# A change to a kernel

A Trainium2 kernel in raw Bass. Each change is traced through the code before it is run; then its result is given, and at the end why.

## The inputs

From the reference program:

~~~python
kernel_name = 'mk_vit_tower_d1_tok_img2048_r4_af148f'
~~~

The reference program's inputs, by name, type and shape:

~~~text
x: float32 [8, 256, 64, 2]
L0_tok_log_dt: float32 [256]
L0_tok_log_w_real: float32 [256, 64]
L0_tok_w_imag: float32 [256, 64]
L0_attn_w_q: float32 [512, 2048]
L0_attn_w_k: float32 [512, 512]
L0_attn_w_v: float32 [512, 512]
L0_attn_w_o: float32 [2048, 512]
L0_ffn_select_weight: float32 [8, 512, 8]
L0_ffn_select_mean_diff: float32 [8, 512]
L0_ffn_imp_center: float32 [8]
L0_ffn_imp_slope: float32 [8]
L0_ffn_lora_update: float32 [8, 512, 8]
L0_ffn_lora_degen: float32 [8, 512, 8]
L0_ffn_bias_w: float32 [8, 512]
L0_ffn_debias_w: float32 [8, 512]
~~~

## The kernel

This version passes the check below. Parts that the changes do not touch are left out, as marked.

~~~python
from contextlib import ExitStack
import numpy as np
import concourse.bass as bass
from concourse import mybir
F32 = mybir.dt.float32
F32R = mybir.dt.float32r
I32 = mybir.dt.int32
ALU = mybir.AluOpType
ACT = mybir.ActivationFunctionType
AX = mybir.AxisListType
P = 128
NB = 8
S = 256
D = 512
NS = 64
NH, NKV, HD = 16, 4, 128
NG = NKV
QH = NH // NKV
KC = D // P
TT = S // P
WC = HD + 2 * HD + QH * HD
# ... lines 22 to 26 left out
NQ = 16
QH8 = P // NQ
# ... lines 29 to 53 left out
NCK = KC + QH
# ... lines 55 to 69 left out
def steps(engine, body, unrolled=()):
# ... lines 71 to 77 left out
def w_width(g):
    return WC if g % 2 == 0 else WC - HD
def key_bank(g, b):
    return 7 if g % 2 == 0 or (isinstance(b, int) and b == 0) else 0
# ... lines 82 to 93 left out
def tower(nc, mix_c, mix_s, log_dt, log_wr, w_im, w_qkv, w_o, w_gate, w_gmul, w_upd, centers, slopes, consts, out):
    v_dram = nc.dram_tensor("later_v", [NB, P, S], F32, kind="Internal").ap()
    x_dram = nc.dram_tensor("mixed", [S, NB, D], F32, kind="Internal").ap()
    top = ExitStack()
    with top:
        def sem(name):
            return top.enter_context(nc.semaphore(name))
# ... lines 101 to 103 left out
        banks = [quad[:, k, :] for k in range(4)]
# ... lines 105 to 114 left out
        wk = sb("w_hi", [P, KC, WC], F32R)
        wl = sb("w_lo", [P, KC, WC], F32R)
# ... lines 117 to 202 left out
        xt_h = sb("xt_hi", [P, NB, KC, S], F32R)
        xt_l = sb("xt_lo", [P, NB, KC, S], F32R)
# ... lines 205 to 233 left out
        def raw_slot(n):
            if n < NCK:
                return n % 2 + (4 if 2 <= n < KC else 0)
            return (n - NCK) % 4
        def raw_chunk(n):
            width = w_width(n // NCK) if n % NCK < KC else D
            k = raw_slot(n)
            if k >= 4:
# ... lines 242 to 251 stand in the diff
            return n + 1 - sum(dve_splits(m) for m in range(n + 1))
        def raw_parts(n):
            return 2 if n % NCK < KC and n // NCK % 2 == 0 else 1
        def raw_turn(n):
            return sum(raw_parts(m) for m in range(n + 1) if raw_slot(m) == raw_slot(n))
        cst_in, par_in, mix_in, gate_in = sem("cst_in"), sem("par_in"), sem("mix_in"), sem("gate_in")
        raw_in = [sem(f"raw_in{k}") for k in range(6)]
        w_hi, w_lo, w_lo_dve = sem("w_hi_done"), sem("w_lo_done"), sem("w_lo_dve_done")
        chain, nrm_parts, nrm_sum = sem("dve_chain"), sem("nrm_parts"), sem("nrm_sum")
        mag_ready, ang_ready, trig_ready = sem("mag_ready"), sem("angles_ready"), sem("trig_ready")
        abs_done, v_done, u_done, rot_done = sem("abs_done"), sem("v_table"), sem("u_table"), sem("rotated_v")
        level_two, wim_in, d_poles, pa_pool, pool_prod, p_mag, p_prod, pa_done, pb_done = (
            sem("level_two"), sem("wim_in"), sem("d_of_poles"), sem("pa_of_pool"), sem("pool_products"), sem("p_times_mag"), sem("p_products"), sem("pa_ready"), sem("pb_ready"))
        left_ready, t2_done = sem("left_ready"), sem("t2_done")
# ... lines 266 to 272 stand in the diff
            sem("early_var"), sem("early_pool"), sem("early_rstd"), sem("early_xn"), sem("early_xt"), sem("early_hi"),
            sem("early_lo"), sem("x_early"))
        pw_done, cw_mm, cw_done = sem("pw_done"), sem("cw_mm"), sem("cw_done")
        ln_st, ln_var, ln_pool, ln_rstd, xn_ready = (
            sem("ln_stats"), sem("ln_var"), sem("ln_pool"), sem("ln_rstd"), sem("xn_ready"))
        xt_ready, xt_hi, xt_lo = sem("xt_ready"), sem("xt_hi_done"), sem("xt_lo_done")
        proj, swapped, kq_cos, rot_sin, kq_rot, kq_hi, kq_lo = (
            sem("proj_ready"), sem("swapped"), sem("kq_cos"), sem("rot_sin"), sem("kq_rotated"), sem("kq_hi_done"),
            sem("kq_lo_done"))
        s_ready, s_masked, p_exp, r_ready, p_norm = (
            sem("scores_ready"), sem("scores_masked"), sem("p_exp"), sem("rinv_ready"), sem("p_norm"))
        tr_ready, pt_hi, pt_lo = sem("tr_ready"), sem("pt_hi_done"), sem("pt_lo_done")
        v_ready, v_hi, v_lo = sem("v_ready"), sem("v_hi_done"), sem("v_lo_done")
        v_next_done, v_stored, v_loaded, ffn_in = sem("v_next_done"), sem("v_stored"), sem("v_loaded"), sem("ffn_in")
        pv_ready, ot_hi, ot_lo = sem("pv_ready"), sem("ot_hi_done"), sem("ot_lo_done")
        o_ready, x_added = sem("o_ready"), sem("x_added")
        f_ready, f_read, gate, e_ready, m_ready = (
            sem("f_ready"), sem("f_read"), sem("gate_chain"), sem("gate_exp"), sem("m_ready"))
        xn_scaled, xn_added, x7_added = sem("xn_scaled"), sem("xn_added"), sem("last_xn_added")
        mt_ready, mt_done, d_ready, out_ready, stored = (
            sem("mt_ready"), sem("mt_done"), sem("d_ready"), sem("out_ready"), sem("stored"))
        block = top.enter_context(nc.Block())
        def half_rows(hh):
            return slice(hh * NS, (hh + 1) * NS)
        def tokens_of(hh, t):
            first = hh * P + t * NS
            return slice(first, first + NS)
        def store_half(engine, bb, t, hh):
            engine.dma_start(out[bb, tokens_of(hh, t), :], x[half_rows(hh), t, bb, :]).then_inc(stored, 16)
        def columns_of(tile, t):
            return tile.rearrange("p (hh t c) -> p t hh c", hh=2, t=TT)[:, t]
        def columns_of_pair(tile, q, t):
            return tile[:, 0, 2 * q:2 * q + 2, :].rearrange("p k (hh t c) -> p k t hh c", hh=2, t=TT)[:, :, t]
        def pair_of(bank):
            return banks[bank][:, 0:S].rearrange("p (k hh c) -> p k hh c", k=2, hh=2)
        def by_rows(tile, j):
            return tile[:].rearrange("p t h (hh c) -> p (h hh) t c", hh=2)[:, 4 * j:4 * j + 4]
# ... lines 310 to 315 left out
        def wait_apart(engine, signal, value, slot):
            engine.wait_ge(signal, value)
            if signal in (ln_var, early_var, r_ready, gate):
                nc.gpsimd.tensor_tensor(spare[:, slot:slot + 1], cst[0:1, 0:1], cst[0:1, 0:1], ALU.add)
            else:
                nc.vector.tensor_copy(spare[:, slot:slot + 1], cst[0:1, 0:1])
        @block.sync
        def _(sp):
            sp.dma_start(lg[:, 0, :], log_dt.rearrange("(hh h) -> hh h", hh=2).unsqueeze(1).to_broadcast(
                [2, NS, P])).then_inc(par_in, 16)
            sp.dma_start(wim[:], w_im).then_inc(wim_in, 16)
            sp.dma_start(cst[:], consts).then_inc(cst_in, 16)
            def load_raw(n):
                g, k = divmod(n, NCK)
                before = [m for m in range(n) if raw_slot(m) == raw_slot(n)]
                if before:
                    wait_split(sp, before[-1])
                elif n >= NCK:
                    sp.wait_ge(xt_ready, 2 * NB)
                if k < KC:
                    sp.dma_start(raw_chunk(n)[:, 0:WC - HD], w_qkv[g, k]).then_inc(raw_in[raw_slot(n)], 16)
                    if g % 2 == 0:
                        sp.dma_start(raw_chunk(n)[:, WC - HD:WC], w_qkv[g + 1, k, :, HD:2 * HD]).then_inc(
                            raw_in[raw_slot(n)], 16)
                else:
                    sp.dma_start(raw_chunk(n), w_o[g, k - KC]).then_inc(raw_in[raw_slot(n)], 16)
            for n in range(KC):
                load_raw(n)
            for hh in range(2):
                rows, cols = slice(hh * NS, (hh + 1) * NS), slice(hh * P, (hh + 1) * P)
                sp.dma_start(cre[rows].rearrange("p q e -> p (q e)"),
                             mix_c[0:NS, cols, :].rearrange("p h c -> p (h c)")).then_inc(mix_in, 16)
                for r in range(2):
                    sp.dma_start(cim[rows, :, r, :],
                                 mix_s[0:NS, cols, :].rearrange("p (q h) c -> p q (h c)", q=NQ)).then_inc(mix_in, 16)
            sp.dma_start(fw_mix[:], w_gate).then_inc(gate_in, 16)
            sp.dma_start(dbs[:], w_gmul).then_inc(gate_in, 16)
            sp.dma_start(ctr[:], centers.unsqueeze(0).to_broadcast([P, NE])).then_inc(gate_in, 16)
            sp.dma_start(slp[:], slopes.unsqueeze(0).to_broadcast([P, NE])).then_inc(gate_in, 16)
            rows = x_dram.rearrange("(hh q m t) c (a j) -> q hh (t c a) m j", hh=2, q=NQ, t=2, j=64)
            def store_mixed(q, s, evacuated):
# ... lines 357 to 362 stand in the diff
            with sp.Fori(0, NQ // 4) as it:
                for s in range(2):
                    store_mixed(it * 2 + s, s, it * 2 + (s + 1))
# ... lines 366 to 383 stand in the diff
            def store_v(g, b):
                sp.wait_ge(v_next_done, (g // 2) * NB + b + 1)
                sp.dma_start(v_dram[b], later).then_inc(v_stored, 16)
            def load_v(g, b):
                sp.wait_ge(v_stored, 16 * (g // 2 + 1) * NB)
                if b:
                    sp.wait_ge(v_lo, g * NB + b)
                sp.dma_start(later, v_dram[b]).then_inc(v_loaded, 16)
            def load_ffn():
                wait_split(sp, NCK * NG - QH)
                sp.dma_start(fw[:], w_gate).then_inc(ffn_in, 16)
                wait_split(sp, NCK * NG - QH + 1)
                sp.dma_start(dw[:], w_upd).then_inc(ffn_in, 16)
# ... lines 397 to 406 left out
            load_raws(KC + 2, NCK)
            store_v(0, 1)
            load_raws(NCK, NCK + 2)
            store_vs(0, 2, NB - 2)
            load_raws(NCK + 2, NCK + KC)
            store_vs(0, NB - 2, NB)
            load_v(1, 0)
            load_raws(NCK + KC, 2 * NCK)
            load_vs(1, 1, 3)
            load_raws(2 * NCK, 2 * NCK + KC)
            load_vs(1, 3, NB)
            load_raws(2 * NCK + KC, 3 * NCK)
            store_vs(2, 0, 2)
            load_raws(3 * NCK, 3 * NCK + KC)
            store_vs(2, 2, NB)
            load_v(3, 0)
            load_raws(3 * NCK + KC, 4 * NCK)
# ... lines 424 to 426 left out
            def store_tile(bb, t, counted, halves=range(2)):
                sp.wait_ge(out_ready, counted)
                for hh in halves:
                    store_half(sp, bb, t, hh)
            with sp.Fori(0, NB - 3) as bb:
# ... lines 432 to 435 left out
            for k, bb in enumerate((NB - 1, NB - 2)):
                for t in range(TT):
                    store_tile(bb, t, 2 * (NB - 2 + k) + t + 1, (0,))
            sp.wait_ge(stored, 16 * 2 * NB * TT)
        @block.gpsimd
        def _(pool):
            def split_lo(n):
                k = n % NCK
                pool.wait_ge(w_hi, n + 1)
                if k < KC:
                    hi, lo = wk[:, k, 0:w_width(n // NCK)], wl[:, k, 0:w_width(n // NCK)]
                else:
                    hi, lo = woh[:, k - KC, :], wol[:, k - KC, :]
                nc.gpsimd.tensor_tensor(lo, raw_chunk(n), hi.bitcast(F32), ALU.subtract).then_inc(w_lo, 1)
            def chunk(q, s):
                grid = lambda t: t.rearrange("p r h (c a) -> p (r h) c a", c=NB)
                nc.gpsimd.tensor_tensor(
                    grid(g2[s][:]),
                    cim[:, q].rearrange("p r (h c) -> p (r h) c", c=NB).unsqueeze(3).to_broadcast([P, 2 * QH8, NB, LE]),
                    pb[:, q].rearrange("p r (h a) -> p (r h) a", a=LE).unsqueeze(2).to_broadcast([P, 2 * QH8, NB, LE]),
                    ALU.mult)
                nc.gpsimd.tensor_tensor(
                    grid(g1[s][:, 1:2]),
                    cre[:, q].rearrange("p (h c) -> p h c", c=NB).unsqueeze(3).to_broadcast([P, QH8, NB, LE]),
                    pa[:, q, 1].rearrange("p (h a) -> p h a", a=LE).unsqueeze(2).to_broadcast([P, QH8, NB, LE]),
# ... lines 461 to 480 left out
            nc.gpsimd.tensor_tensor(flat_level(ang[:, 2]), flat_level(ang[:, 0]), flat_level(rnd[:, 2]),
                                    ALU.subtract).then_inc(ang_ready, 1)
# ... lines 483 to 485 left out
            for k in range(2):
                qs = slice(k * HALF_Q, (k + 1) * HALF_Q)
                m = mag[:, 2].rearrange("p (q h) e -> p q (h e)", q=NQ)[:, qs].unsqueeze(2).to_broadcast(
                    [P, HALF_Q, 2, 64])
                nc.gpsimd.tensor_tensor(ptab[:, qs], ptab[:, qs], m, ALU.mult).then_inc(p_mag, 1)
            def per_pole(t):
                return t[:, HALF_Q * QH8:].rearrange("p (q h) -> p q h", q=HALF_Q).unsqueeze(3).to_broadcast(
                    [P, HALF_Q, QH8, LE])
            second = slice(HALF_Q, NQ)
            grid = lambda t: t.rearrange("p q (h e) -> p q h e", h=QH8)
# ... lines 496 to 504 left out
            for hh in range(2):
                if hh:
                    pool.wait_ge(pb_done, 2)
                with pool.Fori(hh * NQ // 4 or 1, (hh + 1) * NQ // 4) as it:
                    for s in range(2):
                        pool.wait_ge(mixed, it * 2 + (s - 1))
                        chunk(it * 2 + s, s)
            pool.wait_ge(pw_done, KC)
            def early_norm():
                mv, rstd = norm_set(0)["mv"], norm_set(0)["rstd"]
                wait_apart(pool, early_var, 1, 8)
# ... lines 516 to 525 stand in the diff
                nc.gpsimd.tensor_tensor(rstd[:, 1:2], mv[:, 1, 1:2], cst[:, C_EPS:C_EPS + 1], ALU.add).then_inc(ln_pool, 1)
                pool.wait_ge(ln_pool, 1)
                nc.gpsimd.tensor_tensor(rstd[:, 1:2], rstd[:, 1:2], cst[:, C_POW:C_POW + 1], ALU.pow).then_inc(ln_rstd, 1)
            def norm(m):
                rstd = norm_set(m)["rstd"]
                pool.wait_ge(ln_var, m + 1)
                nc.gpsimd.tensor_tensor(rstd, norm_set(m)["mv"][:, :, 1], cst[:, C_EPS:C_EPS + TT], ALU.add).then_inc(ln_pool, 1)
                pool.wait_ge(ln_pool, m + 1)
                nc.gpsimd.tensor_tensor(rstd, rstd, cst[:, C_POW:C_POW + TT], ALU.pow).then_inc(ln_rstd, 1)
            def rotate_sin(s, j):
                view, table, _, _ = rope_view(j)
                pool.wait_ge(swapped, s * 3 + (j + 1))
                nc.gpsimd.tensor_tensor(view(sw), view(sw), table(sinT), ALU.mult).then_inc(rot_sin, 1)
            def kq_rest(s, j):
                _, _, part, flat = rope_view(j)
                pool.wait_ge(kq_hi, s * 3 + (j + 1))
                nc.gpsimd.tensor_tensor(flat(kl), part(kq), flat(kh).bitcast(F32), ALU.subtract).then_inc(kq_lo, 1)
            def rotate(s):
                for j in range(3):
                    rotate_sin(s, j)
# ... lines 546 to 553 stand in the diff
            norm(2)
            rotate_sin(0, 2)
            def add_normed(bb):
                mem = norm_set(NB + bb)
                normed = mem["xn"]
                wait_apart(pool, gate, bb * GATE + GATE, 8)
# ... lines 560 to 565 left out
            def normalise_probs(i):
                for j in range(QH):
                    if j % 2 == 0:
                        wait_apart(pool, r_ready, i * 2 + (j // 2 + 1), 6 + j // 2)
                    for t, cols in ((0, slice(0, P)), (1, slice(P, 3 * P))):
                        last = nc.gpsimd.tensor_scalar(sm[:, j, cols], sm[:, j, cols], rinv[:, 2 * j + t:2 * j + t + 1],
                                                       1.0, ALU.mult, ALU.mult)
                    last.then_inc(p_norm, 1)
            def step(g, b, at):
# ... lines 575 to 583 left out
                if g < NG - 1 and at == NB - 2:
                    for k in range(KC):
                        if not dve_splits((g + 1) * NCK + k):
                            split_lo((g + 1) * NCK + k)
                if at == 0:
                    for k in range(KC, NCK):
                        split_lo(g * NCK + k)
            rotate_sin(1, 0)
            for n in (KC, KC + 1):
                split_lo(n)
# ... lines 594 to 600 left out
            for k in range(KC + 2, NCK):
                split_lo(k)
# ... lines 603 to 625 left out
        def _(act):
            def split_hi(n):
                k = n % NCK
                act.wait_ge(raw_in[raw_slot(n)], 16 * raw_turn(n))
                dst = wk[:, k, 0:w_width(n // NCK)] if k < KC else woh[:, k - KC, :]
                nc.scalar.activation(dst, raw_chunk(n), ACT.Copy).then_inc(w_hi, 1)
# ... lines 632 to 679 left out
            def evacuate(n, s):
                for hh in range(2):
                    last = nc.scalar.activation(st[s][:, hh, :, :].rearrange("p m j -> p (m j)"),
                                                banks[2 * s + hh][:, 0:4 * 64], ACT.Copy)
# ... lines 684 to 698 left out
            for lo, hi in ((1, TURN_AT), (TURN_AT, NQ // 2 - 1)):
                if lo == TURN_AT:
                    turn_p(1)
                with act.Fori(lo, hi) as it:
                    for s in range(2):
# ... lines 704 to 708 left out
                        act.wait_ge(xd_out[s], it * 32)
                        evacuate(it * 2 + s, s)
            for s in range(2):
                act.wait_ge(mixed, NQ - 1 + s)
                act.wait_ge(xd_out[s], (NQ // 2 - 1) * 32)
                evacuate(NQ - 2 + s, s)
            act.wait_ge(cw_mm, 1)
            nc.scalar.activation(cw[:], banks[7][:, 0:FC], ACT.Copy).then_inc(cw_done, 1)
            nc.scalar.activation(rinv[:, 0:1], cst[:, 0:1], ACT.Exp)
            def xt_half(q, t, bank):
                return nc.scalar.activation(columns_of_pair(xt_h, q, t), pair_of(bank), ACT.Copy)
            for q in range(2):
                act.wait_ge(early_xt, q + 1)
                xt_half(q, 0, 5 + q).then_inc(early_hi, 1)
            def xt1(b):
                for q in range(2):
                    act.wait_ge(xt_ready, b * 2 + (q + 1))
                    nc.scalar.activation(xt_h[:, b, 2 * q:2 * q + 2, :].rearrange("p k s -> p (k s)"),
                                         banks[5 + q][:], ACT.Copy).then_inc(xt_hi, 1)
            def xt2(bb, first_bank=5):
                for q in range(2):
                    act.wait_ge(xt_ready, bb * 2 + (2 * NB + q + 1))
                    nc.scalar.activation(xnt[:, 2 * q:2 * q + 2, :].rearrange("p k s -> p (k s)"),
                                         banks[first_bank + q][:], ACT.Copy).then_inc(xt_hi, 1)
            def swap(s, parts=range(3), keys=7):
                for j in parts:
                    view, _, _, _ = rope_view(j)
                    act.wait_ge(proj, s * 3 + (j + 1))
# ... lines 737 to 741 left out
            def round_kq(s, parts=range(3)):
                for j in parts:
                    _, _, part, flat = rope_view(j)
# ... lines 745 to 755 left out
            def keep_next_v(g, b):
                if g % 2 == 0:
                    act.wait_ge(v_ready, b + ((g // 2) * NB + 1))
                    if g or not isinstance(b, int) or b:
                        act.wait_ge(v_stored, b * 16 + 16 * (g // 2) * NB)
                    if g and isinstance(b, int) and b == 0:
                        act.wait_ge(v_lo, g * NB)
                    nc.scalar.activation(v_next[:], v_of(1), ACT.Copy).then_inc(v_next_done, 1)
            for q in range(2):
                act.wait_ge(xt_ready, q + 1)
                xt_half(q, 1, (7, 3)[q]).then_inc(xt_hi, 1)
            swap(0, range(2))
            xt1(1)
            round_kq(0, (0,))
            split_hi(KC)
            swap(0, (2,))
            round_kq(0, (1,))
            split_hi(KC + 1)
            round_kq(0, (2,))
            round_v(0, 0)
# ... lines 776 to 784 left out
            def exponents(i):
                for j in range(QH):
                    act.wait_ge(s_masked, i * 4 + (j + 1))
                    for t, cols in ((0, slice(0, P)), (1, slice(P, 3 * P))):
                        n = 2 * j + t
                        last = nc.scalar.activation(sm[:, j, cols], sm[:, j, cols], ACT.Exp, scale=-1.0,
# ... lines 791 to 800 left out
            def step(g, b, at):
# ... lines 802 to 804 left out
                swap(i + 1, (0,), key_bank(*after))
# ... lines 806 to 815 left out
                if g < NG - 1 and at == NB - 2:
                    act.wait_ge(proj, (8 * (g + 1)) * 3)
                    for k in range(KC):
                        split_hi((g + 1) * NCK + k)
                if at == 0:
                    act.wait_ge(o_ready, 8 * g * 2)
                    for k in range(KC, NCK):
                        split_hi(g * NCK + k)
# ... lines 824 to 839 left out
            for k in range(KC + 2, NCK):
# ... lines 841 to 858 left out
            for t in range(TT):
                act.wait_ge(xt_ready, 2 * (2 * NB - 1) + t + 1)
                nc.scalar.activation(xnt[:, :, t * P:(t + 1) * P], banks[3 + t][:].rearrange("p (k s) -> p k s", k=KC),
                                     ACT.Copy).then_inc(xt_hi, 1)
# ... lines 863 to 873 left out
        def _(dve):
# ... lines 875 to 905 left out
            def reduce_angles(k, src):
                step = ROUND / LE ** k
                link(v.tensor_scalar(flat(rnd[:, k]), flat(src), step, step, ALU.add, ALU.subtract))
                v.tensor_tensor(flat(ang[:, k]), flat(src), flat(rnd[:, k]), ALU.subtract).then_inc(ang_ready, 1)
# ... lines 910 to 956 left out
            v.tensor_copy(d_first, dd[:, :, 0:HALF_Q * QH8]).then_inc(d_poles, 1)
# ... lines 958 to 1002 left out
            for lo, hi in ((1, TURN_AT), (TURN_AT, NQ // 2)):
# ... lines 1004 to 1026 left out
            def norm_stat(src, t):
                v.bn_stats(stats[:, t, :], src(t)).then_inc(ln_st, 1)
            def norm_collect(m):
                wait_apart(dve, ln_st, m * 2 + 2, 4)
                for t in range(TT):
                    last = v.bn_aggr(norm_set(m)["mv"][:, t, :], stats[:, t, :])
                last.then_inc(ln_var, 1)
            def norm_stats(src, m):
                for t in range(TT):
                    norm_stat(src, t)
                norm_collect(m)
            def norm_apply(src, m, second=False):
                mem = norm_set(m)
                dve.wait_ge(ln_rstd, m + 1)
                if second and isinstance(m, int) and m == NB:
                    wait_split(dve, NCK * NG - 1)
                elif second and mem is norm_sets[0]:
                    dve.wait_ge(xn_added, m * 2 - 2 * NB)
                if not isinstance(m, int) or m:
                    dve.wait_ge(xt_ready, m * 2)
                for t in range(TT):
                    last = v.tensor_scalar(mem["xn"][:, t, :], src(t), mem["mv"][:, t, 0:1], mem["rstd"][:, t:t + 1],
                                           ALU.subtract, ALU.mult)
                last.then_inc(xn_ready, 1)
            def tokens(b):
                return lambda t: x[:, t, b, :]
            def xt_rest(b):
                for q in range(2):
                    dve.wait_ge(xt_hi, b * 2 + (q + 1))
                    v.tensor_tensor(xt_l[:, b, 2 * q:2 * q + 2, :].rearrange("p k s -> p (k s)"), banks[5 + q][:],
                                    xt_h[:, b, 2 * q:2 * q + 2, :].rearrange("p k s -> p (k s)").bitcast(F32),
                                    ALU.subtract).then_inc(xt_lo, 1)
            def rope(s, j, keys=7):
                view, table, _, _ = rope_view(j)
# ... lines 1061 to 1063 left out
            def rope_add(s, j):
                view, _, _, _ = rope_view(j)
# ... lines 1066 to 1068 left out
            def v_rest(g, s):
                dve.wait_ge(v_hi, s + 1)
                v.tensor_tensor(vl[:], v_of(0) if g % 2 == 0 else v_next[:], vh[:].bitcast(F32),
                                ALU.subtract).then_inc(v_lo, 1)
            def half_apply(t):
                mem = norm_set(0)
                return v.tensor_scalar(mem["xn"][:, t, :], x[:, t, 0, :], mem["mv"][:, t, 0:1], mem["rstd"][:, t:t + 1],
                                       ALU.subtract, ALU.mult)
# ... lines 1077 to 1102 stand in the diff
                dve.wait_ge(kq_hi, s * 3 + (j + 1))
                v.tensor_tensor(flat(kl), part(kq), flat(kh).bitcast(F32), ALU.subtract).then_inc(kq_lo, 1)
            rope(0, 0)
            dve.wait_ge(x_third, 64)
            norm_stats(tokens(2), 2)
            rope(0, 1)
# ... lines 1109 to 1120 left out
            def gate_read(bb, bank=0):
                dve.wait_ge(cw_done, 1)
                dve.wait_ge(f_ready, bb + 1)
                read_gates(norm_set(NB + bb), banks[bank][:].rearrange("p (t c) -> p t c", t=TT), TT)
            def read_gates(mem, f, tiles):
                v.tensor_tensor(mem["gu"], f[:, :, 0:64], cw[:, 0:64].unsqueeze(1).to_broadcast([P, tiles, 64]), ALU.subtract)
                v.scalar_tensor_tensor(mem["score"], f[:, :, 64:72], -2.0,
                                       cw[:, 64:72].unsqueeze(1).to_broadcast([P, tiles, NE]), ALU.mult, ALU.add)
                v.tensor_tensor(mem["gm"], f[:, :, 72:FC], cw[:, 72:FC].unsqueeze(1).to_broadcast([P, tiles, 64]),
                                ALU.subtract).then_inc(f_read, 1)
# ... lines 1131 to 1138 left out
            def gate_scores(bb, mem=None, tiles=TT):
# ... lines 1140 to 1150 left out
                then(v.tensor_tensor(z, z, ctr[:].unsqueeze(1).to_broadcast([P, tiles, NE]), ALU.subtract))
# ... lines 1152 to 1160 left out
            def last_scores(bb, mem, f, tiles):
# ... lines 1162 to 1164 left out
                v.tensor_tensor(gu, f[:, :, 0:64], cw[:, 0:64].unsqueeze(1).to_broadcast([P, tiles, 64]), ALU.subtract)
# ... lines 1166 to 1174 left out
                then(v.tensor_tensor(z, z, ctr[:].unsqueeze(1).to_broadcast([P, tiles, NE]), ALU.subtract))
                then(v.tensor_tensor(z, z, slp[:].unsqueeze(1).to_broadcast([P, tiles, NE]), ALU.mult))
                assert n[0] == GATE_Z
                v.tensor_tensor(mem["gm"], f[:, :, 72:FC], cw[:, 72:FC].unsqueeze(1).to_broadcast([P, tiles, 64]),
                                ALU.subtract)
# ... lines 1180 to 1214 left out
            def attn_rest(i, j, first_bank=1):
                dve.wait_ge(ot_hi, i * 2 + (j + 1))
                v.tensor_tensor(by_rows(otl, j), natural(banks[first_bank + j]), by_rows(oth, j).bitcast(F32),
                                ALU.subtract).then_inc(ot_lo, 1)
            def masked_scores(i, first=False, v_group=None):
                for j in range(QH):
                    wait_apart(dve, s_ready, i * 4 + (j + 1), j)
                    for t, cols, m in ((0, slice(0, P), mask[:, P:2 * P]), (1, slice(P, 3 * P), mask)):
                        n = 2 * j + t
                        last = v.tensor_tensor_reduce(out=sm[:, j, cols], in0=banks[3 + j][:, cols], in1=m,
# ... lines 1225 to 1235 left out
            def probs_rest(i):
                for j in range(3):
                    dve.wait_ge(pt_hi, i * 3 + (j + 1))
                    v.tensor_tensor(ptl[:, j, :], banks[5 + j][:], pth[:, j, :].bitcast(F32),
                                    ALU.subtract).then_inc(pt_lo, 1)
            def step(g, b, at):
                i = b + 8 * g
                masked_scores(i, v_group=g)
                if needs_norm1(g, at):
                    norm_stats(tokens(b + 3), b + 3)
                if needs_ffn(g, at):
                    norm_apply(tokens(b - 2), b + (NB - 2), second=True)
                reciprocals(i)
                rope(i + 1, 0, key_bank(*step_after(g, b, at)))
# ... lines 1250 to 1259 left out
                rope(i + 1, 2)
                rope_add(i + 1, 2)
                probs_rest(i)
                if needs_norm1(g, at):
                    norm_apply(tokens(b + 3), b + 3)
                if needs_ffn(g, at):
# ... lines 1266 to 1276 stand in the diff
                    norm_stats(tokens(b - 1), b + (NB - 1))
                attn_rest(i, 0)
            masked_scores(0, True)
            reciprocals(0, (0,))
            v_rest(0, 0)
            norm_apply(tokens(2), 2)
# ... lines 1283 to 1291 left out
            dve.wait_ge(x_rest, 16 * 4 * 5)
            norm_stats(tokens(3), 3)
            norm_apply(tokens(3), 3)
# ... lines 1295 to 1299 left out
            norm_apply(tokens(NB - 3), 2 * NB - 3, second=True)
# ... lines 1301 to 1304 left out
            norm_stat(tokens(NB - 2), 0)
# ... lines 1306 to 1308 left out
            norm_stat(tokens(NB - 2), 1)
            norm_collect(2 * NB - 2)
            gate_read(NB - 3, 2)
            attn_rest(last, 0, 0)
            norm_apply(tokens(NB - 2), 2 * NB - 2, second=True)
# ... lines 1314 to 1316 left out
            def last_stats(t):
                dve.wait_ge(x_added, 2 * last + t + 1)
                norm_stat(tokens(NB - 1), t)
                wait_apart(dve, ln_st, 2 * (2 * NB - 1) + t + 1, 4)
                v.bn_aggr(norm_set(2 * NB - 1)["mv"][:, t, :], stats[:, t, :]).then_inc(tile_var, 1)
            def last_apply(t):
                mem = norm_set(2 * NB - 1)
                dve.wait_ge(tile_rstd, t + 1)
                v.tensor_scalar(mem["xn"][:, t, :], x[:, t, NB - 1, :], mem["mv"][:, t, 0:1], mem["rstd"][:, t:t + 1],
                                ALU.subtract, ALU.mult).then_inc(tile_xn, 1)
# ... lines 1327 to 1348 left out
        def _(pe):
            mmul = nc.tensor.matmul
            def split_product(dst, parts, start=True, stop=True):
                n = len(parts)
                for k, (lh, ll, rh, rl) in enumerate(parts):
                    mmul(dst, lh, rh, start=start and k == 0, stop=False, skip_group_check=True)
                    mmul(dst, ll, rh, start=False, stop=False, skip_group_check=True)
                    last = mmul(dst, lh, rl, start=False, stop=stop and k == n - 1, skip_group_check=True)
                return last
            def chunk(s):
                for m in range(QH8 // 2):
                    for k, (g, r) in enumerate(((g1, 0), (g1, 1), (g2, 0), (g2, 1))):
                        for t in range(2):
                            for hh in range(2):
                                rows = slice(hh * NS, (hh + 1) * NS)
                                last = mmul(banks[2 * s + hh][t * 64:(t + 1) * 64, m * 64:(m + 1) * 64],
                                            g[s][rows, r, 2 * m + t, :], bt[s][rows, r, 2 * m + t, :],
                                            start=m == 0 and k == 0, stop=m == QH8 // 2 - 1 and k == 3,
                                            skip_group_check=True)
                last.then_inc(mixed, 1)
            def lead(s):
                pair = lambda t: t[s][0:NS, 0, 0:2, :].rearrange("p h e -> p (h e)")
                mmul(banks[2 * s][:, 4 * P - 2:4 * P], pair(g1), pair(bt)[:, 0:2], start=True, stop=True, skip_group_check=True)
            def keep_warm(count, bank=0, width=512):
                for _ in range(count):
                    mmul(banks[bank][:, 0:width], ident, cst[:, 0:width], start=True, stop=True)
            pe.wait_ge(cst_in, 16)
            pe.wait_ge(v_done, 1)
            keep_warm(5)
            with pe.Fori(0, NQ // 2) as it:
# ... lines 1379 to 1387 left out
            for k in range(KC):
                last = mmul(banks[7][:, 0:FC], ones[:], pw[:, k, 0:FC], start=k == 0, stop=k == KC - 1)
            last.then_inc(cw_mm, 1)
            pe.wait_ge(banks_free, 2 + NQ)
            keep_warm(2)
            def half_transposes(t, in_banks, done):
                for q in range(2):
                    for k in range(2):
                        col = (2 * q + k) * P
                        last = nc.tensor.transpose(banks[in_banks[q]][:, k * P:(k + 1) * P], xn[:, t, col:col + P], ident)
# ... lines 1398 to 1404 stand in the diff
                    for k in range(2):
                        for t in range(TT):
                            col = (2 * q + k) * P
                            if natural:
                                dst = columns_of(banks[first_bank + q][:, k * S:(k + 1) * S], t)
                            else:
                                dst = banks[first_bank + q][:, k * S + t * P:k * S + (t + 1) * P]
                            last = nc.tensor.transpose(dst, normed[:, t, col:col + P], ident)
                    last.then_inc(xt_ready, 1)
            def w_parts(b, first):
                cols = slice(first, first + HD)
                return [(wk[:, k, cols], wl[:, k, cols], xt_h[:, b, k, :], xt_l[:, b, k, :]) for k in range(KC)]
            def project_k(g, b):
                split_product(banks[key_bank(g, b)][:, 0:S], w_parts(b, 0)).then_inc(proj, 1)
            def project_k_by_chunks(g, b):
                parts = w_parts(b, 0)
                for k in range(KC - 1):
                    pe.wait_ge(w_lo, first_of_pool(g * NCK + k))
                    split_product(banks[key_bank(g, b)][:, 0:S], parts[k:k + 1], start=k == 0, stop=False)
                wait_split(pe, g * NCK + KC - 1)
                split_product(banks[key_bank(g, b)][:, 0:S], parts[KC - 1:], start=False).then_inc(proj, 1)
            def project_q(g, b, j):
                for h in range(2):
                    last = split_product(banks[1 + j][:, h * S:(h + 1) * S], w_parts(b, (2 + 2 * j + h) * HD))
                last.then_inc(proj, 1)
            def project_v(g, b):
                pair = lambda w, k: w[:, k, HD:].rearrange("p (n c) -> p n c", c=HD)[:, 0:6:5, :]
                for t in range(TT):
                    rows = slice(t * P, (t + 1) * P)
                    last = split_product(banks[0][:, t * 2 * HD:(t + 1) * 2 * HD].rearrange("p (n c) -> p n c", c=HD),
                                         [(xt_h[:, b, k, rows], xt_l[:, b, k, rows], pair(wk, k), pair(wl, k))
# ... lines 1436 to 1453 left out
            def gate_tile(t, bank):
                for k in range(KC):
                    last = mmul(banks[bank][:, t * S:t * S + FC], xnt[:, k, t * P:(t + 1) * P], fw[:, k, :],
# ... lines 1457 to 1468 left out
            def update_tile(rows, bank):
                mmul(banks[bank][:], rows, dw[:], start=True, stop=True).then_inc(d_ready, 1)
# ... lines 1471 to 1474 left out
            def out_heads(t, bank, heads):
                parts = [(oth[:, t, h, :], otl[:, t, h, :], woh[:, h, :], wol[:, h, :])
                         for h in heads]
                return split_product(banks[bank][:], parts, start=heads[0] == 0, stop=heads[-1] == QH - 1)
            def out_product(i):
                for t in range(TT):
                    out_heads(t, 3 + t, range(QH)).then_inc(o_ready, 1)
            pe.wait_ge(cst_in, 16)
            def first_tokens(b):
                pe.wait_ge(xn_ready, b + 1)
                pe.wait_ge(xt_lo, 2 * b)
                transpose_tokens(b)
            pe.wait_ge(cw_done, 1)
# ... lines 1488 to 1501 stand in the diff
            project_v(0, 0)
            pe.wait_ge(xt_lo, 4)
            pe.wait_ge(swapped, 1)
            pe.wait_ge(kq_cos, 1)
            project_k(0, 1)
            def scores(i, first=False, no_output=False):
                pe.wait_ge(kq_lo, i * 3 + 2)
                for j in range(QH):
# ... lines 1510 to 1516 left out
                    mmul(bank[:, 0:P], kq[:, 1 + j, 0:P], kq[:, 0, 0:P], start=True, stop=True, skip_group_check=True)
                    qs = slice(S + j * P, S + (j + 1) * P)
                    split_product(bank[:, P:3 * P], [(kh[:, qs], kl[:, qs], kh[:, 0:S], kl[:, 0:S])]).then_inc(s_ready, 1)
# ... lines 1520 to 1530 left out
            def attend(i, first_bank=1):
                pe.wait_ge(pt_lo, i * 3 + 3)
                pe.wait_ge(v_lo, i + 1)
                for j in range(2):
                    split_product(banks[first_bank + j][:], [(vh[:, 0, :], vl[:, 0, :], pth[:, j, :], ptl[:, j, :])], stop=False)
                    second = banks[first_bank + j][:].rearrange("p (h s) -> p h s", h=2)[:, :, P:S]
                    cols = slice(j * S, (j + 1) * S)
                    split_product(second, [(vh[:, 1, :], vl[:, 1, :], pth[:, 2, cols].rearrange("p (h s) -> p h s", h=2),
                                            ptl[:, 2, cols].rearrange("p (h s) -> p h s", h=2))],
                                  start=False).then_inc(pv_ready, 1)
            def step(g, b, at):
                i = b + 8 * g
                scores(i, no_output=g == 0 and at == 1)
                def between():
                    if needs_xt(g, at):
                        pe.wait_ge(xn_ready, b + 3)
                        pe.wait_ge(s_masked, i * 4 + 4)
                        transpose_tokens(b + 2)
                    if needs_ffn(g, at):
                        pe.wait_ge(xn_ready, b + (NB - 1))
# ... lines 1551 to 1557 left out
                def gate_part():
                    if at == 2:
                        pe.wait_ge(ffn_in, 32)
                    pe.wait_ge(xt_hi, b * 2 + (2 * NB - 2))
# ... lines 1562 to 1564 left out
                if g == 0 and at < NB - 1:
                    pe.wait_ge(xt_lo, b * 2 + 4)
# ... lines 1567 to 1574 left out
                if needs_xt(g, at):
                    pe.wait_ge(xt_lo, b * 2 + 6)
# ... lines 1577 to 1579 left out
                if at == 1:
                    wait_split(pe, g * NCK + NCK - 1)
# ... lines 1582 to 1593 left out
            pe.wait_ge(xn_ready, 3)
# ... lines 1595 to 1600 left out
            pe.wait_ge(xt_lo, 6)
# ... lines 1602 to 1604 left out
            keep_warm(1, 3)
# ... lines 1606 to 1616 left out
            pe.wait_ge(xn_ready, 2 * NB - 2)
# ... lines 1618 to 1624 left out
            pe.wait_ge(xt_hi, 2 * (2 * NB - 2))
# ... lines 1626 to 1633 left out
            pe.wait_ge(xn_ready, 2 * NB - 1)
# ... lines 1635 to 1637 left out
            def last_transposes(t):
# ... lines 1639 to 1642 left out
                last_part.then_inc(xt_ready, 1)
            last_transposes(0)
            pe.wait_ge(xt_hi, 2 * (2 * NB - 1))
            gate_product(NB - 2, 0)
            last_transposes(1)
            for t in range(TT):
                pe.wait_ge(xt_hi, 2 * (2 * NB - 1) + t + 1)
                last_part = gate_tile(t, 1)
            last_part.then_inc(f_ready, 1)
# ... lines 1652 to 1658 stand in the diff
                mm_rows(NB - 2 + k, 1 + 6 * k)
            keep_warm(1, 4, S)
            for k, in_banks in ((1, (3, 4)), (0, (2, 0))):
                pe.wait_ge(mt_done, NB - k)
                pe.wait_ge(out_ready, 2 * (NB - 3))
                for t in range(TT):
                    update_tile(mt_both[:, k * S + t * P:k * S + (t + 1) * P], in_banks[t])
def kernel(x, L0_tok_log_dt, L0_tok_log_w_real, L0_tok_w_imag, L0_attn_w_q, L0_attn_w_k, L0_attn_w_v, L0_attn_w_o,
# ... lines 1667 to 1674 left out
    wk = a(L0_attn_w_k).reshape(KC, P, NG, HD).transpose(2, 0, 1, 3)
# ... lines 1676 to 1678 left out
    arrays = {
# ... lines 1680 to 1682 left out
        "log_wr": a(L0_tok_log_w_real).reshape(2, P, NS).transpose(0, 2, 1).reshape(P, P),
        "w_im": a(L0_tok_w_imag).reshape(2, P, NS).transpose(0, 2, 1).reshape(P, P),
        "w_qkv": np.concatenate([wk, wv, wq], axis=-1),
# ... lines 1686 to 1705 left out
~~~

## The check

Each version is built for the chip and then run in the instruction-level simulator with its race detector on. The run must end, and the outputs must be finite and agree with the reference within bounds. A version can fail by a data race, a semaphore race, a deadlock, NaN or inf, wrong values, a read of memory that it has not written, or a refusal by the build. The simulator fills memory that was never written with NaN and refuses most reads of bytes that still belong to an earlier tile. The race detector takes semaphore waits and drains, with what follows from them, as order. Queue order serves between TensorE's matmuls and transposes, except in the row-tile case below; on another engine it does not order a compute instruction's write after an earlier compute instruction's read, whatever the distance. It also counts as data races, when nothing orders them, two engines on one PSUM bank and 32-partition quadrant, reads included; two matmuls from different row tiles of one tiling mode into one bank and quadrant; and two Pool instructions in which different Q7 cores both read or both write the same 16 partitions, the cores being counted from each operand's start partition. A wait on an engine's compute instruction covers its earlier compute instructions. Most reads of SBUF or PSUM bytes last written under another tensor's name are refused, padding included.

## Change 1, to the kernel above

~~~diff
--- before.py
+++ after.py
@@ -242,10 +242,11 @@
                 return raw_more[:, k - 4, 0:width]
             return raw[:, k, 0:width] if k < 2 else norm_mem[:, (k - 2) * WC:(k - 2) * WC + width]
         def dve_splits(n):
-            return n >= NCK and n % NCK == KC - 1
+            return n < KC or n % NCK == KC - 1
         def wait_split(engine, n):
             by_dve = sum(dve_splits(m) for m in range(n + 1))
-            engine.wait_ge(w_lo, n + 1 - by_dve)
+            if n + 1 - by_dve:
+                engine.wait_ge(w_lo, n + 1 - by_dve)
             if by_dve:
                 engine.wait_ge(w_lo_dve, by_dve)
         def first_of_pool(n):
@@ -266,7 +267,8 @@
         b_ready, edges, g1_ready, g2_ready, mixed, banks_free, xd_out = (
             sem("b_ready"), sem("b_edges"), sem("g1_ready"), sem("g2_ready"), sem("mixed_ready"), sem("banks_free"),
             [sem("xd_out0"), sem("xd_out1")])
-        x_first, x_second, x_third, x_rest = sem("x_first"), sem("x_second"), sem("x_third"), sem("x_rest")
+        x_first, x_ahead, x_second, x_third, x_rest = (
+            sem("x_first"), sem("x_ahead"), sem("x_second"), sem("x_third"), sem("x_rest"))
         tile_var, tile_eps, tile_rstd, tile_xn = (
             sem("last_tile_var"), sem("last_tile_eps"), sem("last_tile_rstd"), sem("last_tile_xn"))
         early_var, early_pool, early_rstd, early_xn, early_xt, early_hi, early_lo, x_early = (
@@ -357,6 +359,11 @@
                 sp.wait_ge(banks_free, 2 + evacuated)
                 for hh in range(2):
                     sp.dma_start(rows[q, hh], st[s][:, hh, :, :]).then_inc(xd_out[s], 16)
+            def load_first(rows):
+                for hh in range(2):
+                    to, of = half_rows(hh), tokens_of(hh, 1)
+                    sp.dma_start(x[to.start + rows.start:to.start + rows.stop, 1, 0, :],
+                                 x_dram[of.start + rows.start:of.start + rows.stop, 0, :]).then_inc(x_first, 16)
             def load_tokens(t, b, done):
                 for hh in range(2):
                     sp.dma_start(x[half_rows(hh), t, b, :], x_dram[tokens_of(hh, t), b, :]).then_inc(done, 16)
@@ -366,18 +373,23 @@
             for s in range(2):
                 sp.wait_ge(xd_out[s], 16 * 2 * (NQ // 4))
             load_tokens(0, 0, x_early)
-            for b, done in ((1, x_second), (2, x_third), (3, x_rest), (4, x_rest), (5, x_rest), (6, x_rest), (7, x_rest)):
+            for b, done in ((1, x_ahead), (2, x_third), (3, x_rest), (4, x_rest), (5, x_rest), (6, x_rest)):
                 q = NQ // 2 + b - 1
                 store_mixed(q, q % 2, q + 1)
                 load_tokens(0, b, done)
+            store_mixed(NQ - 2, 0, NQ - 1)
+            for s in range(2):
+                sp.wait_ge(xd_out[s], 16 * 2 * (NQ // 2 - 1))
+            load_first(slice(0, NS - 2 * QH8))
             store_mixed(NQ - 1, 1, NQ)
             for s in range(2):
                 sp.wait_ge(xd_out[s], 16 * 2 * (NQ // 2))
-            load_tokens(1, 0, x_first)
+            load_first(slice(NS - 2 * QH8, NS))
             load_tokens(1, 1, x_second)
             load_tokens(1, 2, x_third)
             load_raw(KC)
             load_raw(KC + 1)
+            load_tokens(0, NB - 1, x_rest)
             for b in range(3, NB):
                 load_tokens(1, b, x_rest)
             later = v_next[:].rearrange("p t d -> p (t d)")
@@ -516,10 +528,7 @@
                 nc.gpsimd.tensor_scalar(rstd[:, 0:1], mv[:, 0, 1:2], EPS, 1.0, ALU.add, ALU.mult).then_inc(early_pool, 1)
                 pool.wait_ge(early_pool, 1)
                 nc.gpsimd.tensor_tensor(rstd[:, 0:1], rstd[:, 0:1], cst[:, C_POW:C_POW + 1], ALU.pow).then_inc(early_rstd, 1)
-            split_lo(0)
             early_norm()
-            for n in range(1, KC - 1):
-                split_lo(n)
             def second_norm():
                 mv, rstd = norm_set(0)["mv"], norm_set(0)["rstd"]
                 pool.wait_ge(ln_var, 1)
@@ -546,8 +555,6 @@
                 for j in range(3):
                     kq_rest(s, j)
             second_norm()
-            pool.wait_ge(xn_ready, 1)
-            split_lo(KC - 1)
             norm(1)
             rotate_sin(0, 0)
             rotate_sin(0, 1)
@@ -1077,26 +1084,37 @@
             def half_rest(q, t, bank):
                 return v.tensor_tensor(columns_of_pair(xt_l, q, t), pair_of(bank), columns_of_pair(xt_h, q, t).bitcast(F32),
                                        ALU.subtract)
+            def split_lo(n):
+                k, cols = n % NCK, slice(0, w_width(n // NCK))
+                dve.wait_ge(w_hi, n + 1)
+                v.tensor_tensor(wl[:, k, cols], raw_chunk(n), wk[:, k, cols].bitcast(F32), ALU.subtract).then_inc(w_lo_dve, 1)
             dve.wait_ge(x_early, 32)
             norm_stat(tokens(0), 0)
             wait_apart(dve, ln_st, 1, 4)
             v.bn_aggr(norm_set(0)["mv"][:, 0, :], stats[:, 0, :]).then_inc(early_var, 1)
+            split_lo(0)
             dve.wait_ge(early_rstd, 1)
             half_apply(0).then_inc(early_xn, 1)
+            split_lo(1)
+            split_lo(2)
             for q in range(2):
                 dve.wait_ge(early_hi, q + 1)
                 half_rest(q, 0, 5 + q).then_inc(early_lo, 1)
-            dve.wait_ge(x_first, 32)
+            split_lo(3)
+            dve.wait_ge(x_ahead, 32)
+            norm_stat(tokens(1), 0)
+            dve.wait_ge(x_first, 64)
             norm_stat(tokens(0), 1)
-            wait_apart(dve, ln_st, 2, 4)
+            wait_apart(dve, ln_st, 3, 4)
             v.bn_aggr(norm_set(0)["mv"][:, 1, :], stats[:, 1, :]).then_inc(ln_var, 1)
             dve.wait_ge(ln_rstd, 1)
             half_apply(1).then_inc(xn_ready, 1)
             for q in range(2):
                 dve.wait_ge(xt_hi, q + 1)
                 half_rest(q, 1, (7, 3)[q]).then_inc(xt_lo, 1)
-            dve.wait_ge(x_second, 64)
-            norm_stats(tokens(1), 1)
+            dve.wait_ge(x_second, 32)
+            norm_stat(tokens(1), 1)
+            norm_collect(1)
             norm_apply(tokens(1), 1)
             def kq_rest(s, j):
                 _, _, part, flat = rope_view(j)
@@ -1266,11 +1284,7 @@
                     gates(b - 2)
                 add_output(i - 1, (b - 1) if at else NB - 1, (0,))
                 if g < NG - 1 and at == NB - 2:
-                    n = (g + 1) * NCK + KC - 1
-                    dve.wait_ge(w_hi, n + 1)
-                    cols = slice(0, w_width(g + 1))
-                    v.tensor_tensor(wl[:, KC - 1, cols], raw_chunk(n), wk[:, KC - 1, cols].bitcast(F32),
-                                    ALU.subtract).then_inc(w_lo_dve, 1)
+                    split_lo((g + 1) * NCK + KC - 1)
                 add_output(i - 1, (b - 1) if at else NB - 1, (1,))
                 if needs_norm2(g, at):
                     wait_apart(dve, x_added, i * 2, 5)
@@ -1398,7 +1412,7 @@
                     last.then_inc(done, 1)
             pe.wait_ge(early_xn, 1)
             half_transposes(0, (5, 6), early_xt)
-            keep_warm(4)
+            keep_warm(6)
             def transpose_tokens(m, first_bank=5, natural=True):
                 normed = norm_set(m)["xn"]
                 for q in range(2):
@@ -1488,14 +1502,18 @@
             pe.wait_ge(xn_ready, 1)
             half_transposes(1, (7, 3), xt_ready)
             keep_warm(1)
-            wait_split(pe, KC - 2)
+            wait_split(pe, KC - 1)
+            pe.wait_ge(early_hi, 2)
+            pe.wait_ge(xt_hi, 2)
+            first_keys, parts = banks[key_bank(0, 0)][:, 0:S], w_parts(0, 0)
+            for k, (lh, ll, rh, _) in enumerate(parts):
+                mmul(first_keys, lh, rh, start=k == 0, stop=False, skip_group_check=True)
+                mmul(first_keys, ll, rh, start=False, stop=False, skip_group_check=True)
             pe.wait_ge(early_lo, 2)
             pe.wait_ge(xt_lo, 2)
-            pe.wait_ge(cw_done, 1)
-            first_keys, parts = banks[key_bank(0, 0)][:, 0:S], w_parts(0, 0)
-            split_product(first_keys, parts[:KC - 1], stop=False)
-            wait_split(pe, KC - 1)
-            split_product(first_keys, parts[KC - 1:], start=False).then_inc(proj, 1)
+            for k, (lh, _, _, rl) in enumerate(parts):
+                last = mmul(first_keys, lh, rl, start=False, stop=k == KC - 1, skip_group_check=True)
+            last.then_inc(proj, 1)
             project_q(0, 0, 0)
             first_tokens(1)
             project_q(0, 0, 1)
@@ -1652,7 +1670,7 @@
             update_tile(mt[:, P:2 * P], 3)
             update_rows(NB - 3)
             update_product(NB - 3)
-            keep_warm(3, 4)
+            keep_warm(2, 4)
             pe.wait_ge(m_ready, NB - 1)
             pe.wait_ge(mt_done, NB - 2)
             for k in (1, 0):
~~~

### Trace

1. Hunks in order.
 - `dve_splits`, `wait_split`: chunks 0 to 3 now belong to the Vector engine; `w_lo`, `w_lo_dve`.
 - New semaphore `x_ahead`.
 - New `load_first`: part loads of `x[:, 1, 0, :]`, `x_first`.
 - Sync sequence: (0,1) signals `x_ahead`, q=14 is stored outside the loop, a part load goes before q=15, and (0,7) moves behind two `load_raw` calls.
 - Pool loses `split_lo(0..3)` and one `xn_ready` wait.
 - Vector gains `split_lo`, calls 0 to 3, an early `norm_stat(tokens(1), 0)`, and new counts for `x_first`, `ln_st`, `x_second`.
 - Step code calls `split_lo`.
 - PE: `keep_warm(6)`; the first key projection is reordered, in bank `key_bank(0, 0)`; the last `keep_warm` is shortened.

2. Split counts. KC=4 and NCK=8, so the Vector chunks are 0, 1, 2, 3, 11, 19, 27. `wait_split(3)`: 4-4=0, the Pool wait is skipped, `w_lo_dve >= 4`. `wait_split(4)`: `w_lo >= 1`, `w_lo_dve >= 4`. `wait_split(11)`: `w_lo >= 7` (Pool chunks 4 to 10) and `w_lo_dve >= 5`. `first_of_pool(8)` is 9-4=5, the Pool chunks 4 to 8. The counts agree.

3. Raw slots. Chunk 4 reuses slot 0 after chunk 0: `wait_split(sp, 0)` gives `w_lo_dve >= 1`. Chunk 5 waits for 2. Each split follows `dve.wait_ge(w_hi, n + 1)`, so the ScalarE reader is covered too. Could Sync and Vector block each other? Split 1 sits behind `early_rstd`, which needs `x_early` and mixer work, and every load and store behind these comes before `load_raw(KC)` in Sync's queue. No cycle. ScalarE shows no `split_hi(0..3)` from the evacuations on, so these come before `split_hi(KC)` in left-out lines and do not depend on late Vector work in the printed ones.

4. Part loads. QH8=8, so the first part has rows 0 to 47: tokens hh*128+64 to hh*128+111, which are q=8 to 13. q=14 and 15 hold tokens 112 to 127, the second part. Before the first part, Sync waits for 16*2*7=224 on each `xd_out`. Store 14 is already in flight on `xd_out[0]`: can its increments meet the 224 while q=12 is still writing? Store 14 waits for `banks_free` 17, which follows ScalarE's evacuation of q=14, and that waited `xd_out[s] >= (NQ // 2 - 1) * 32` = 224. So q=12 had landed before store 14 was issued. `xd_out[1]` has exactly seven stores. The suspicion closes. The second part waits for 256 on both.

5. Load totals. `x_first`: 4 DMAs, 64, and Vector waits 64. `x_ahead`: 32. `x_second`: 32. `x_rest`: (0,3..6), (0,7), (1,3..7) make 10*32=320, equal to `16 * 4 * 5`. All agree.

6. Statistics. `norm_stat(tokens(1), 0)` overwrites `stats[:, 0, :]`, which the early `bn_aggr` read. Is the write ordered after that read? `bn_aggr` increments `early_var`, Pool waits for it and raises `early_rstd`, and Vector waits for that first. Ordered. `ln_st` then runs 2 (tokens 1, t=0), 3 (tokens 0, t=1), and the wait is 3. `norm_stat(tokens(1), 1)` overwrites `stats[:, 1, :]` after `ln_rstd >= 1`, which follows `ln_var`. It brings `ln_st` to 4, and `norm_collect(1)` waits for 1*2+2=4.

7. Pool without its splits. `second_norm` waits `ln_var >= 1`, `norm(1)` waits `ln_var >= 2`, `rotate_sin` waits `swapped`. The removed `xn_ready` wait could protect `rstd` of set 0 against `norm(1)`. If that reuses the set, `ln_var >= 2` comes from a later Vector instruction than `half_apply(1)` and covers it. Closed.

8. Vector `split_lo`. Inputs are the raw chunk and `wk` in SBUF, the output is `wl`, all legal for this engine. PE reads `wl` after `w_lo_dve >= 4`. Closed.

9. PE around `early_xt`. `keep_warm(6)` writes bank 0 behind `banks_free`, with no printed reader then. The dropped `cw_done` wait in the first projection is also present just before `xn_ready`, so the ScalarE read of bank 7 for `cw` is ordered before the next use.

10. First key projection. `half_transposes(1, (7, 3), xt_ready)` writes token half 1 into columns 0 to 255 of banks 7 and 3. ScalarE reads them in `xt_half(q, 1, (7, 3)[q]).then_inc(xt_hi, 1)`. Vector reads them again: `dve.wait_ge(xt_hi, q + 1)`, then `half_rest(q, 1, (7, 3)[q]).then_inc(xt_lo, 1)`, whose input is `pair_of(bank)`, columns 0 to 255 of bank 7 for q=0.
 `key_bank(0, 0)` returns 7 because `g % 2 == 0`. So `first_keys` is `banks[7][:, 0:S]`, the same bytes. Before the change its first matmul came after `pe.wait_ge(xt_lo, 2)`. Now PE waits `wait_split(pe, KC - 1)`, `early_hi >= 2`, `xt_hi >= 2`, and issues eight matmuls, the first with `start=True`, before `pe.wait_ge(xt_lo, 2)`.

11. Does any of those waits imply that Vector has read bank 7? `w_lo_dve >= 4` comes from `split_lo(3)`, issued before `x_first` and before `half_rest(0, 1, 7)`. `early_hi` and `xt_hi` come from ScalarE, and ScalarE's second `xt_half` waits only for `xt_ready`, not `xt_lo`. `xn_ready >= 1` also precedes the `half_rest` read. Nothing orders the PE write after the Vector read.

12. Effect. After `xt_hi` = 1 Vector may start on bank 7; after `xt_hi` = 2 PE writes it. The same bank and all four quadrants are touched by two engines, which the Trainium skill (PSUM) describes as a collision that hardware does not arbitrate; the bytes overlap as well. If Vector is late, `xt_l` gets key sums minus `xt_h`. Bank 3 is not written by these matmuls. The shorter last `keep_warm(2, 4)` only drops dummy matmuls and orders nothing.

13. Weighing. Counts, partial loads, statistics and slots hold. The one fault is the unordered PE write to bank 7 against Vector's `half_rest(0, 1, 7)` read. It is present on every schedule as a missing order and occurs early, before any output. Wrong values could follow, but the race detector should meet the conflict first. The forecast is a data race on PSUM bank 7.

Verdict before the run: it fails with a data race (chance of passing: 3 in 100).

### Result

The version failed with a data race.

~~~text
PsumBankConflict: PSUM bank conflict (core 0): PE WRITE(bank7) and the earlier DVE READ(bank7) both use PSUM bank 7, partitions 0-31, and nothing orders them: the earlier instruction is DVE instruction #158 and engine PE is only synchronized with DVE instructions through #157.
Prior Instruction I-3026 : DVE TensorTensor wait:S[xt_hi_done]>=1 out=[dt.float32r@xt_lo_set+64:[[8192, 128], [128, 4], [1, 64]]] in=[dt.float32@bank7_set:[[512, 128], [1, 256]], dt.float32@xt_hi_set+64:[[8192, 128], [128, 4], [1, 64]]] op=AluOpType.subtract  update:S[xt_lo_done]++1
Current Instruction I-4901 :  PE Matmult wait:S[xt_hi_done]>=2 out=[dt.float32@bank7_set:[[512, 128], [1, 256]]] in=[dt.float32r@xt_hi_set:[[8192, 128], [1, 256]], dt.float32r@w_hi_set:[[3584, 128], [1, 128]]] start_tensor_calc=True stop_tensor_calc=False tile_size=(128, 128) tile_position=(0, 0) 
~~~

## Trying a fix

Steps 10 and 11 found this fault: I-4901 is the first `first_keys` matmul behind `xt_hi` 2, and I-3026, DVE #158, is `half_rest(0, 1, 7)`. Its increment makes `xt_lo` 1, which PE must await before writing bank 7; PE knows DVE only through #157.

~~~diff
--- before.py
+++ after.py
@@ -1506,4 +1506,5 @@
             pe.wait_ge(early_hi, 2)
             pe.wait_ge(xt_hi, 2)
+            pe.wait_ge(xt_lo, 1)
             first_keys, parts = banks[key_bank(0, 0)][:, 0:S], w_parts(0, 0)
             for k, (lh, ll, rh, _) in enumerate(parts):
~~~

`xt_lo` reaches 1 only when Vector has read bank 7, and its later increment follows on the same engine, so the count is sound. Vector's read needs `xt_hi` 1, which needs no key matmul, so no cycle arises. Bank 3 is still covered by the later wait for 2. The remaining risk is a second fault in left-out lines, such as memory shared with the chunks whose splits moved to Vector. Chance of passing: 85 in 100.

The patched version passed the check.

The run confirms the patch in the simulator; the patched version was not run on a chip. `pe.wait_ge(xt_lo, 1)` cures the fault, with no more order than bank 7 needs: it gives up the overlap of the early key matmuls with Vector's bank 7 subtraction, and still does not make them wait for the bank 3 one. The forecast's memory sharing was a guess at left-out lines; the check met no such fault. No other printed place needs the mend.

## Why change 1 failed

The stated check asks for an order between two engines on one PSUM bank and quadrant, reads included, and the Trainium skill (PSUM) gives the same rule. Before the change `pe.wait_ge(xt_lo, 2)` supplied it ahead of the whole first key product. A run on a chip could go wrong (not run): by that page a collision raises an error and can corrupt the read.

The trace in hindsight. Step 10 decided it, by setting `banks[7][:, 0:S]` against `pair_of(bank)`; step 11 then ruled out every PE wait as an order for that read. Both hold. Recounted: `wait_split(11)` gives 7 and 5, `x_first` 64, `x_rest` 320, `ln_st` 1, 2, 3, 4, and q=8 to 13 for the first part load. The patched version's pass supports steps 2 to 8 in the simulator, since it keeps those hunks. Step 3 leaned on left-out `split_hi` calls for chunks 0 to 3, step 4 on left-out `banks_free` increments, and step 7 on an unseen `norm_set` mapping. Steps 1 and 12 call the shortened `keep_warm(2, 4)` the last one, but the printed code has `keep_warm(1, 4, S)` after it; nothing turned on that. The trace named no second fault, and the run of the patched version showed none.

To carry over. When a change moves a wait later to start matmuls early, check the destination bank as well as the operands: the moved wait may also be what ordered another engine's read or write of that bank, in the same quadrants, before the first matmul's write.
